# A change to a kernel

A Trainium2 kernel in raw Bass. Each change is traced through the code before it is run; then its result is given, and at the end why.

## The inputs

From the reference program:

~~~python
kernel_name = 'mk_xattn_ffn_d2_seqx_r8_beb0a2'
~~~

The reference program's inputs, by name, type and shape:

~~~text
x: float32 [16, 128, 256]
ctx_512: float32 [16, 128, 64]
L0_ffn_classifier_w: float32 [12, 256]
L0_ffn_e_score_correction_bias: float32 [12]
L0_ffn_gate_w: float32 [8, 128, 256]
L0_ffn_up_w: float32 [8, 128, 256]
L0_ffn_down_w: float32 [8, 256, 128]
L1_xattn_Wq: float32 [2048, 256]
L1_xattn_w_kc_q: float32 [16, 128, 192]
L1_xattn_w_kc_kv: float32 [16, 128, 64]
L1_xattn_W_qr: float32 [16, 192, 64]
L1_xattn_W_kr: float32 [16, 64, 64]
L1_xattn_Wo: float32 [256, 2048]
L1_ffn_w_gate: float32 [1024, 256]
L1_ffn_w_up: float32 [1024, 256]
L1_ffn_w_down: float32 [256, 1024]
~~~

## The kernel

This version passes the check below. Parts that the changes do not touch are left out, as marked.

~~~python
from contextlib import ExitStack
from types import SimpleNamespace
import concourse.bass as bass
import numpy as np
from concourse import mybir
F32 = mybir.dt.float32
F32R = mybir.dt.float32r
BF16 = mybir.dt.bfloat16
U32 = mybir.dt.uint32
ALU = mybir.AluOpType
ACT = mybir.ActivationFunctionType
AX = mybir.AxisListType
B, S, E = 16, 128, 256
CE = 64
EPS = 1e-5
HALVES = E // 128
GROUPS = B // 4
PRODUCTS = ((0, 0), (0, 1), (1, 0))
KV, G, D = 8, 4, 8
# ... lines 20 to 23 left out
VCOLS = KV * (D + 1)
EXPERTS, ZERO, INTER = 8, 4, 128
ROUTES = EXPERTS + ZERO
TOP_SCALE = 1.5
# ... lines 28 to 33 stand in the diff
    engine.wait_ge(semaphore, value)
def inside(n, count):
    return not isinstance(n, int) or 0 <= n < count
def spread(ap, axis, count):
    v = ap.unsqueeze(axis)
    shape = list(v.shape)
    shape[axis] = count
    return v.to_broadcast(shape)
def run_of(ap, j, count=4):
    return ap.rearrange("p (j b) s -> p j b s", b=count)[:, j, :, :]
def load_stage(nc, m, d):
    with ExitStack() as scope:
        sem = lambda name: scope.enter_context(nc.semaphore(name))
# ... lines 47 to 50 left out
        block = scope.enter_context(nc.Block())
        @block.sync
        def _(sp):
            for i in range(4):
                sp.dma_start(m.x[:, 4 * i:4 * i + 4, :], d["x"][:, 4 * i:4 * i + 4, :]).then_inc(x_loaded[i], 16)
            sp.dma_start(m.wraw[:, 0:2048].rearrange("p (k n) -> p k n", k=HALVES), d["gate"]).then_inc(m.experts_loaded, 16)
            sp.dma_start(m.wraw[:, 2048:4096].rearrange("p (k n) -> p k n", k=HALVES), d["up"]).then_inc(m.experts_loaded, 16)
            sp.dma_start(m.wraw[:, 4096:6144].rearrange("p (x n) -> p x n", x=EXPERTS), d["down"]).then_inc(m.experts_loaded, 16)
            sp.dma_start(m.routes_raw[:, :, :], d["routes"]).then_inc(m.experts_loaded, 16)
        @block.scalar
        def _(act):
            act.dma_start(m.ktraw[:, :, :, :], d["ctx_rows"]).then_inc(ctxt_loaded, 16)
            act.dma_start(m.ident[:, :], d["ident"]).then_inc(const_loaded, 16)
            act.dma_start(m.diag[:, :], d["diag"]).then_inc(const_loaded, 16)
            act.dma_start(m.route_bias[:, :], d["route_bias"]).then_inc(const_loaded, 16)
            act.dma_start(m.route_number[:, :], d["route_number"]).then_inc(const_loaded, 16)
            act.dma_start(m.c[:, :, :], d["ctx"]).then_inc(ctx_loaded, 16)
            act.wait_ge(ctxt_loaded, 16)
            for i in range(4):
                act.activation(m.kt[:, 4 * i:4 * i + 4, :, :], m.ktraw[:, 4 * i:4 * i + 4, :, :],
                               ACT.Copy).then_inc(kt_hi, 1)
            act.wait_ge(const_loaded, 64)
            act.activation(m.ident16[:, :], m.ident[:, :], ACT.Copy)
            act.wait_ge(ctx_loaded, 16)
        @block.vector
        def _(dve):
            for i in range(4):
                dve.wait_ge(x_loaded[i], 16)
                for b in range(4 * i, 4 * i + 4):
                    dve.bn_stats(m.parts[:, b, :], m.x[:, b, :]).then_inc(parts_made, 1)
            mean_and_variance(dve, m, parts_made, stats_made)
            for i in range(4):
                dve.wait_ge(kt_hi, i + 1)
                rows = slice(KV4 * D, 2 * KV4 * D)
                dve.tensor_tensor(m.kt[rows, 4 * i:4 * i + 4, :, :], m.ktraw[rows, 4 * i:4 * i + 4, :, :],
                                  m.kt[rows, 4 * i:4 * i + 4, :, :].bitcast(F32), ALU.subtract).then_inc(kt_lo, 1)
        @block.gpsimd
        def _(pool):
            pool.memset(m.minus_half[:, :], -0.5).then_inc(half_made, 1)
            pool.memset(m.eps[:, :], EPS)
            pool.wait_ge(stats_made, B)
            pool.wait_ge(half_made, 1)
            reciprocal_deviation(pool, m, var_made)
# ... lines 94 to 101 left out
def grouped_attention(nc, m):
    scale = float(D) ** -0.5
    with ExitStack() as scope:
        sb = lambda name, shape, dt=F32: scope.enter_context(nc.sbuf_tensor(name, shape, dt))
        sem = lambda name: scope.enter_context(nc.semaphore(name))
# ... lines 107 to 116 left out
        bank = lambda k: m.bank(k)
# ... lines 118 to 120 left out
        w_hi, routes_hi = sem("w_hi"), sem("routes_hi")
# ... lines 122 to 128 left out
        block = scope.enter_context(nc.Block())
# ... lines 130 to 140 left out
        def _(pe):
# ... lines 142 to 201 left out
        def _(act):
# ... lines 203 to 226 left out
        def _(dve):
# ... lines 228 to 274 left out
        def _(pool):
# ... lines 276 to 295 left out
            def split_weights(n):
                raw = m.wraw[:, :].rearrange("p (n c) -> p n c", n=B)
# ... lines 298 to 314 left out
def turn_rows(nc, m, routes=False):
    with ExitStack() as scope:
        sb = lambda name, shape, dt=F32: scope.enter_context(nc.sbuf_tensor(name, shape, dt))
        sem = lambda name: scope.enter_context(nc.semaphore(name))
# ... lines 319 to 325 left out
        block = scope.enter_context(nc.Block())
# ... lines 327 to 332 left out
        def _(pe):
# ... lines 334 to 354 left out
        def _(act):
            def body(j):
                if inside(j, GROUPS):
                    for par in range(2):
                        n = 2 * j + par
                        act.wait_ge(y_turned, n + 1)
                        act.activation(pair(0, n), y_ps[par], ACT.Copy).then_inc(y_hi, 1)
                if routes and inside(j - 1, GROUPS):
                    act.wait_ge(logits_made, j)
                    act.activation(m.logits_t[:, j - 1, :], logit_ps[0:ROUTES, :], ACT.Copy).then_inc(logits_kept, 1)
            steps(act, body)
        @block.vector
        def _(dve):
            def normalise(n, par):
                wait(dve, y_turned, n - 1)
                for b in range(2):
                    dve.tensor_scalar(y[par][:, b, :], m.x[:, 2 * n + b, :], m.mv[:, 2 * n + b, 0:1],
                                      m.rstd[:, 2 * n + b, :], ALU.subtract, ALU.mult).then_inc(y_made, 1)
            def split(n, par):
                dve.wait_ge(y_hi, n + 1)
                dve.tensor_tensor(pair(1, n), y_ps[par], pair(0, n).bitcast(F32), ALU.subtract).then_inc(y_lo, 1)
            def body(j):
                if inside(j, GROUPS):
                    normalise(2 * j, 0)
                if inside(j - 1, GROUPS):
                    split(2 * j - 1, 1)
                if inside(j, GROUPS):
                    normalise(2 * j + 1, 1)
                    split(2 * j, 0)
            steps(dve, body)
def choose_routes(dve, m, r, then):
    big = 1e30
# ... lines 387 to 394 left out
        then(dve.scalar_tensor_tensor(out=r.number[:, :, :], in0=mask[:, :, :], scalar=-2.0 * ROUTES,
                                      in1=spread(m.route_number[:, :], 1, B), op0=ALU.mult, op1=ALU.add))
# ... lines 397 to 402 left out
    then(dve.scalar_tensor_tensor(out=r.e[:, :, :], in0=r.e[:, :, :], scalar=TOP_SCALE, in1=r.first[:, :, :],
                                  op0=ALU.mult, op1=ALU.mult))
def routed_experts(nc, m, d):
    with ExitStack() as scope:
        sb = lambda name, shape, dt=F32: scope.enter_context(nc.sbuf_tensor(name, shape, dt))
        sem = lambda name: scope.enter_context(nc.semaphore(name))
        N = 4 * S
        UNITS = GROUPS * EXPERTS
        LO = 32
        WROWS = LO + EXPERTS
# ... lines 413 to 417 left out
        weights = sb("r_weights", [S, B, WROWS])
        weights_t = sb("r_weights_t", [WROWS, GROUPS, N], F32R)
        select = sb("r_select", [WROWS, EXPERTS, 128], F32R)
        tanh = [sb(f"tanh{i}", [INTER, N]) for i in range(2)]
        gated = [sb(f"gated{i}", [INTER, N]) for i in range(2)]
# ... lines 423 to 431 stand in the diff
        selected, affine, affine_made = sem("selected"), sem("affine"), sem("affine_made")
        w_zero, w_turned, w_hi, w_lo = (sem(n) for n in ("w_zero", "w_turned", "w_hi2", "w_lo2"))
        gate_made, up_made, tanh_made, gated_made, inner_made = (
            sem(n) for n in ("e_gate", "e_up", "e_tanh", "e_gated", "e_inner"))
# ... lines 436 to 441 stand in the diff
                for x in range(EXPERTS):
                    step(EXPERTS * j + x, j, x)
                    if isinstance(j, int) and x == 0:
                        routes()
# ... lines 446 to 452 stand in the diff
            sp.dma_start(m.kv_cos[:, :], d["kv_cos"]).then_inc(m.rope_loaded, 16)
            sp.dma_start(m.kv_sin[:, :], d["kv_sin"]).then_inc(m.rope_loaded, 16)
            sp.dma_start(m.kvt_cos[:, :], d["kvt_cos"]).then_inc(m.rope_loaded, 16)
# ... lines 456 to 469 stand in the diff
                pe.wait_ge(selected, 1)
            def step(u, j, x):
# ... lines 472 to 478 stand in the diff
                                t = pe.matmul(out, w_at(pw, w + k * EXPERTS * INTER + x * INTER, INTER),
                                              run_of(m.yt[:, py, k, :, :], j).rearrange("p b s -> p (b s)"),
# ... lines 481 to 487 stand in the diff
                    pe.wait_ge(h_lo, u - 1)
                    if expert == 0:
                        wait(pe, x_made, j)
                    for q, (ph, pw) in enumerate(PRODUCTS):
                        for s in range(4):
                            t = pe.matmul(down_ps[:, s, :], ht[par][:, ph, s * S:(s + 1) * S],
                                          w_at(pw, 4 * FFN + expert * E, E),
# ... lines 495 to 500 stand in the diff
            t.then_inc(logits_turned, 1)
            steps(pe, step, routes)
        @block.scalar
        def _(act):
# ... lines 505 to 511 stand in the diff
                    act.wait_ge(gate_made, u + 1)
                    wait(act, gated_made, u - 1)
                    act.activation(tanh[par][:, :], gate_ps[par], ACT.Tanh, scale=0.5).then_inc(tanh_made, 1)
                if inside(u - 1, UNITS):
# ... lines 516 to 521 stand in the diff
        @block.vector
        def _(dve):
            count = [0]
            def then(instruction):
                count[0] += 1
                instruction.then_inc(route, 1)
                dve.wait_ge(route, count[0])
# ... lines 529 to 535 stand in the diff
                if inside(u, UNITS):
                    dve.wait_ge(tanh_made, u + 1)
                    wait(dve, inner_made, u - 1)
                    dve.scalar_tensor_tensor(out=gated[par][:, :], in0=tanh[par][:, :], scalar=1.0, in1=gate_ps[par],
                                             op0=ALU.add, op1=ALU.mult).then_inc(gated_made, 1)
                    dve.wait_ge(gated_made, u + 1)
                    dve.wait_ge(up_made, u + 1)
                    wait(dve, h_made, u - 1)
                    dve.scalar_tensor_tensor(out=inner[par][:, :], in0=gated[par][:, :], scalar=0.5, in1=up_ps[par],
                                             op0=ALU.mult, op1=ALU.mult).then_inc(inner_made, 1)
                if inside(u - 1, UNITS):
# ... lines 547 to 562 stand in the diff
            dve.wait_ge(exp_made, 1)
            choose_routes(dve, m, r, then)
            dve.wait_ge(w_zero, 1)
            for rows in (0, LO):
                then(dve.tensor_copy(weights[:, :, rows:rows + EXPERTS], r.e[:, :, 0:EXPERTS]))
            then(dve.tensor_reduce(r.total[:, :], r.e[:, :, EXPERTS:], AX.X, ALU.add))
            assert count[0] == ROUTE_STEPS
            steps(dve, step, routes)
            mean_and_variance(dve, m, parts_made, stats_made)
        @block.gpsimd
        def _(pool):
            pool.memset(weights[:, :, :], 0.0).then_inc(w_zero, 1)
            pool.tensor_tensor(select[:, :, :], spread(m.ident[0:WROWS, 0:EXPERTS], 2, 128),
                               spread(m.ident[0:WROWS, LO:WROWS], 2, 128), ALU.add).then_inc(selected, 1)
            pool.wait_ge(route, ROUTE_STEPS)
            pool.tensor_tensor(factor[:, :], r.total[:, :], m.rstd[:, :, 0], ALU.mult).then_inc(affine, 1)
            pool.wait_ge(affine, 1)
            pool.tensor_tensor(offset[:, :], factor[:, :], m.mv[:, :, 0], ALU.mult).then_inc(affine, 1)
            pool.wait_ge(affine, 2)
            pool.tensor_scalar(factor[:, :], factor[:, :], 1.0, None, ALU.add).then_inc(affine, 1)
            pool.wait_ge(affine, 3)
            pool.tensor_tensor(m.x[:, :, :], m.x[:, :, :], spread(factor[:, :], 2, E), ALU.mult).then_inc(affine, 1)
            pool.wait_ge(affine, 4)
            pool.tensor_tensor(m.x[:, :, :], m.x[:, :, :], spread(offset[:, :], 2, E), ALU.subtract).then_inc(affine_made, 1)
            def step(u, j, x):
                old = 1 - x % 2
                if inside(u, UNITS) and 0 < x < ROTARY_STEPS:
                    pool.wait_ge(rotated, ROTARY_STEPS * j + x)
                if inside(u - 1, UNITS):
# ... lines 592 to 597 stand in the diff
            pool.wait_ge(stats_made, B)
            reciprocal_deviation(pool, m, var_made)
def rotate_context(pool, m, rotated, j, k):
    half = CE // 2
    kvr, kvs, c, kh, kl = (run_of(v[:, :, :], j) for v in (m.kvr, m.kvs, m.c, m.kh, m.kl))
    t, u = run_of(m.ctx_t[:, 0, :, :], j), run_of(m.ctx_t[:, 1, :, :], j)
    if k == 0:
        pool.wait_ge(m.rope_loaded, 96)
        pool.tensor_tensor(kvr, c, spread(m.kv_cos[:, :], 1, 4), ALU.mult)
        pool.tensor_tensor(kvs[:, :, 0:half], c[:, :, half:], spread(m.kv_sin[:, 0:half], 1, 4), ALU.mult)
        step = pool.tensor_tensor(kvs[:, :, half:], c[:, :, 0:half], spread(m.kv_sin[:, half:], 1, 4), ALU.mult)
    elif k == 1:
        step = pool.tensor_tensor(kvr, kvr, kvs, ALU.add)
    elif k == 2:
        step = pool.tensor_tensor(t, t, spread(m.kvt_cos[:, :], 1, 4), ALU.mult)
    elif k == 3:
        step = pool.tensor_tensor(u, u, spread(m.kvt_sin[:, :], 1, 4), ALU.mult)
    elif k == 4:
        step = pool.tensor_tensor(t, t, u, ALU.add)
    elif k == 5:
        step = pool.tensor_copy(kh, t)
    elif k == 6:
        step = pool.tensor_tensor(kl, run_of(m.ctx_t[0:CE, 0, :, :], j), run_of(m.kh[0:CE, :, :], j).bitcast(F32),
                                  ALU.subtract)
    step.then_inc(rotated, 1)
def latent_attention(nc, m, d):
    with ExitStack() as scope:
        sb = lambda name, shape, dt=F32: scope.enter_context(nc.sbuf_tensor(name, shape, dt))
        sem = lambda name: scope.enter_context(nc.semaphore(name))
        STEPS = HEADS * GROUPS
        N = 4 * S
# ... lines 629 to 632 left out
        turned = [sb(f"turned{i}", [CQH, 4, N]) for i in range(2)]
# ... lines 634 to 637 left out
        inverse = [sb(f"l_inverse{i}", [S, 4]) for i in range(2)]
        p = [sb(f"p{i}", [S, 4, S]) for i in range(2)]
        pt = [sb(f"l_pt{i}", [S, N]) for i in range(2)]
        bank = lambda k: m.bank(k)
        big_ps, q_ps, s_ps = [bank(0)[0:CQH, :], bank(1)[0:CQH, :]], bank(2), [bank(3), bank(4)]
        pt_ps, ctx_ps, a_ps, bc_ps = bank(5), bank(6), bank(7), bank(7)
        loaded = [sem(f"l_loaded{i}") for i in range(2)]
        a_made, b_made, c_made = sem("l_a_made"), sem("l_b_made"), sem("l_c_made")
        a_hi, a_lo, b_kept, c_hi, c_lo = (sem(n) for n in ("l_a_hi", "l_a_lo", "l_b_kept", "l_c_hi", "l_c_lo"))
        big = [sem("l_big0"), sem("l_big1")]
# ... lines 648 to 652 left out
        block = scope.enter_context(nc.Block())
# ... lines 654 to 669 left out
        def _(sp):
            def load(h, par):
                wait(sp, c_made, h - 1)
                sp.dma_start(wide[par][:, :], d["wide"][h, :, :]).then_inc(loaded[par], 16)
                sp.dma_start(narrow[par][:, :], d["narrow"][h, :, :]).then_inc(loaded[par], 16)
            load(0, 0)
            load(1, 1)
            with sp.Fori(1, HEADS // 2) as i:
                load(2 * i, 0)
                load(2 * i + 1, 1)
        @block.tensor
        def _(pe):
# ... lines 682 to 696 left out
            def step(n, i, k):
# ... lines 698 to 749 left out
        def _(act):
# ... lines 751 to 760 left out
            def step(n, i, k):
# ... lines 762 to 788 left out
        def _(dve):
# ... lines 790 to 802 left out
            def step(n, i, k):
                par, old = k % 2, 1 - k % 2
                if inside(n, STEPS):
                    dve.wait_ge(big[0], n + 1)
                    wait(dve, narrowed, n - 1)
                    rotate(turned[par][:, 0, :], big_ps[0], m.rope[:, 0, :])
                    rotate(turned[par][:, 1, :], big_ps[0], m.rope[:, 1, :]).then_inc(turned0, 1)
                if inside(n - 3, STEPS):
                    dve.wait_ge(exp_made, n - 2)
                    wait(dve, normed, n - 4)
                    dve.reciprocal(inverse[old][:, :], total[old][:, :]).then_inc(inverted, 1)
                if inside(n, STEPS):
                    dve.wait_ge(big[1], n + 1)
                    rotate(turned[par][:, 2, :], big_ps[1], m.rope[:, 2, :])
                    rotate(turned[par][:, 3, :], big_ps[1], m.rope[:, 3, :]).then_inc(turned1, 1)
# ... lines 818 to 821 left out
                if inside(n - 2, STEPS):
                    dve.wait_ge(scored, n - 1)
                    wait(dve, exp_made, n - 3)
                    dve.tensor_reduce(negmax[par][:, :], s_ps[par].rearrange("s (b l) -> s b l", b=4),
                                      AX.X, ALU.max, negate=True).then_inc(max_made, 1)
            steps(dve, step, prepare)
        @block.gpsimd
        def _(pool):
            def step(n, i, k):
                par, old = k % 2, 1 - k % 2
                if inside(n - 3, STEPS):
                    pool.wait_ge(inverted, n - 2)
                    pool.tensor_tensor(p[old][:, :, :], p[old][:, :, :], spread(inverse[old][:, :], 2, S),
                                       ALU.mult).then_inc(normed, 1)
                if inside(n, STEPS):
                    pool.wait_ge(turned1, n + 1)
                    pool.wait_ge(turned0, n + 1)
                    pool.tensor_tensor(q[par][:, 0, :], turned[par][:, 0, :], turned[par][:, 2, :], ALU.add)
# ... lines 840 to 919 stand in the diff
    UNIT = 2.0 ** -6
    F8 = mybir.dt.float8e4
    with ExitStack() as scope:
        sb = lambda name, shape, dt=F32: scope.enter_context(nc.sbuf_tensor(name, shape, dt))
        sem = lambda name: scope.enter_context(nc.semaphore(name))
        PAIRS = HEADS // 2
        XB, HB = E // MX, FFN // MX
# ... lines 927 to 951 left out
        gate_made, up_made, tanh_made, gated_made, h_made = (
            [sem(f"f_{n}{i}") for i in range(2)] for n in ("gate_made", "up_made", "tanh_made", "gated_made", "h_made"))
# ... lines 954 to 956 left out
        block = scope.enter_context(nc.Block())
# ... lines 958 to 966 left out
        def _(sp):
            def store(n):
                sp.wait_ge(x_made, n + 1)
                sp.dma_start(out[:, n, :], m.x[:, n, :]).then_inc(stored, 16)
            with sp.Fori(0, B) as n:
                store(n)
            sp.wait_ge(stored, 16 * B)
        @block.tensor
        def _(pe):
            def body(n, par):
# ... lines 977 to 991 left out
                if inside(n - 1, B):
                    pe.wait_ge(yq_kept, n)
                    for half in range(2):
                        wait(pe, h_made[half], n - 1)
                        for i, (bank, made) in enumerate(((gate_ps[half], gate_made[half]), (up_ps[half], up_made[half]))):
# ... lines 997 to 1000 left out
                            t.then_inc(made, 1)
# ... lines 1002 to 1015 left out
        def _(act):
            def body(n, par):
                old = 1 - par
                if inside(n, B):
                    wait(act, projected, n - 1)
                    act.activation(cs[par][:, 0, :, :], m.ctxt[:, :, :].rearrange("p k (b s) -> p b k s", s=S)[:, n, :, :],
                                   ACT.Copy).then_inc(cs_hi, 1)
                if inside(n - 1, B):
                    act.wait_ge(yq_turned, n)
                    wait(act, up_made[1], n - 2)
                    act.activation(yqt[old][:, :], y_ps, ACT.Copy).then_inc(yq_kept, 1)
                    for half in range(2):
                        act.wait_ge(gate_made[half], n)
                        wait(act, gated_made[half], n - 1)
                        act.activation(tanh[half][:, :], gate_ps[half], ACT.Tanh, scale=0.5).then_inc(tanh_made[half], 1)
                if inside(n - 2, B):
                    act.wait_ge(hq_turned, n - 1)
                    wait(act, down_made, n - 3)
                    act.activation(hqt[par][:, :], h_ps, ACT.Copy).then_inc(hq_kept, 1)
            steps(act, body)
        @block.vector
        def _(dve):
            def combine(n, par, half):
                dve.wait_ge(tanh_made[half], n + 1)
                wait(dve, h_made[1 - half], n + half)
                dve.scalar_tensor_tensor(out=gated[:, :], in0=tanh[half][:, :], scalar=1.0, in1=gate_ps[half],
                                         op0=ALU.add, op1=ALU.mult).then_inc(gated_made[half], 1)
                dve.wait_ge(gated_made[half], n + 1)
                dve.wait_ge(up_made[half], n + 1)
                if half == 0:
                    wait(dve, h8_made, n - 1)
# ... lines 1047 to 1058 stand in the diff
                old = 1 - par
                blocks = lambda v: v.rearrange("p (n c) -> p n c", c=MX)
                if inside(n - 3, B):
                    dve.wait_ge(down_made, n - 2)
                    dve.tensor_tensor(m.x[:, n - 3, :], m.x[:, n - 3, :], down_ps, ALU.add).then_inc(x_made, 1)
                if inside(n - 2, B):
                    dve.wait_ge(h_made[0], n - 1)
                    dve.wait_ge(h_made[1], n - 1)
                    wait(dve, hq_made, n - 2)
                    scales(h_step, n - 2, hscale, hinverse, h[par][:, :])
                if inside(n, B):
                    dve.wait_ge(projected, n + 1)
                    dve.tensor_tensor(m.x[:, n, :], m.x[:, n, :], proj_ps, ALU.add).then_inc(x_mid, 1)
# ... lines 1072 to 1079 left out
                if inside(n - 2, B):
# ... lines 1081 to 1086 left out
                    dve.tensor_tensor(blocks(hq[par][:, :]), blocks(hc[:, :]), spread(hscale[:, :], 2, MX),
                                      ALU.mult).then_inc(hq_made, 1)
                if inside(n - 1, B):
                    combine(n - 1, old, 1)
                if inside(n, B):
# ... lines 1092 to 1094 left out
                    dve.tensor_scalar(y[:, :].rearrange("s (k g d) -> s g k d", k=KV, g=G),
                                      m.x[:, n, :].rearrange("s (g k d) -> s g k d", k=KV, g=G),
                                      mv[par][:, 0:1], rstd[par][:, :], ALU.subtract, ALU.mult).then_inc(y_made, 1)
# ... lines 1098 to 1100 left out
                    dve.tensor_tensor(blocks(y8[:, :]), blocks(y[:, :]), spread(yinverse[:, :], 2, MX),
                                      ALU.mult, saturate=False).then_inc(y_made, 1)
# ... lines 1103 to 1107 left out
                    dve.tensor_tensor(blocks(yq[par][:, :]), blocks(yc[:, :]), spread(yscale[:, :], 2, MX),
                                      ALU.mult).then_inc(yq_made, 1)
            steps(dve, body)
        @block.gpsimd
        def _(pool):
            def body(n, par):
                if inside(n, B):
                    pool.wait_ge(cs_hi, n + 1)
                    pool.tensor_tensor(cs[par][:, 1, :, :], m.ctxt[:, :, :].rearrange("p k (b s) -> p b k s", s=S)[:, n, :, :],
                                       cs[par][:, 0, :, :].bitcast(F32), ALU.subtract).then_inc(cs_lo, 1)
                if inside(n - 2, B):
                    pool.wait_ge(h_step, 6 * (n - 1))
                    wait(pool, hc_made, n - 2)
                    pool.tensor_tensor(m.pool_pause[:, :], m.minus_half[:, 0:1], m.minus_half[:, 0:1], ALU.add)
                    pool.tensor_tensor(h8[:, :].rearrange("p (n c) -> p n c", c=MX),
                                       h[par][:, :].rearrange("p (n c) -> p n c", c=MX),
                                       spread(hinverse[:, :], 2, MX), ALU.mult, saturate=False).then_inc(h8_made, 1)
                if inside(n, B):
                    pool.wait_ge(stats_made, n + 1)
                    wait(pool, yq_made, n - 1)
                    pool.tensor_tensor(var[par][:, :], mv[par][:, 1:2], m.eps[:, :], ALU.add).then_inc(var_made, 1)
                    pool.wait_ge(var_made, 2 * n + 1)
                    pool.tensor_tensor(rstd[par][:, :], var[par][:, :], m.minus_half[:, 0:1], ALU.pow).then_inc(var_made, 1)
            steps(pool, body)
class Memory:
    def __init__(self, nc, scope):
        sb = lambda name, shape, dt=F32: scope.enter_context(nc.sbuf_tensor(name, shape, dt))
# ... lines 1135 to 1145 left out
        self.routes_raw = sb("routes_raw", [128, HALVES, ROUTES])
        self.routes = sb("routes", [128, 2, HALVES, ROUTES], F32R)
        self.experts_loaded = scope.enter_context(nc.semaphore("experts_loaded"))
        self.kv_cos, self.kv_sin = sb("kv_cos", [S, CE]), sb("kv_sin", [S, CE])
        self.kvt_cos, self.kvt_sin = sb("kvt_cos", [2 * CE, S]), sb("kvt_sin", [2 * CE, S])
        self.rope, self.kvr = sb("rope", [CQH, 4, S]), sb("kvr", [S, B, CE])
        self.kh, self.kl = sb("kh", [2 * CE, B, S], F32R), sb("kl", [CE, B, S], F32R)
# ... lines 1153 to 1158 stand in the diff
        return self.ps[:, k, :] if k < 6 else self.ps16[:, k - 6, :].bitcast(F32)
def program(nc, d, out):
    with ExitStack() as scope:
        m = Memory(nc, scope)
        with ExitStack() as experts:
            m.wsplit = experts.enter_context(nc.sbuf_tensor("wsplit", [128, 2, 6144], F32R))
            with ExitStack() as first:
                sb = lambda name, shape, dt=F32: first.enter_context(nc.sbuf_tensor(name, shape, dt))
# ... lines 1167 to 1172 left out
            m.yt = experts.enter_context(nc.sbuf_tensor("yt_experts", [128, 2, HALVES, B, S], F32R))
            turn_rows(nc, m, routes=True)
            with ExitStack() as context:
                m.ctx_t = context.enter_context(nc.sbuf_tensor("ctx_t", [2 * CE, 2, B, S], F32))
                m.kvs = context.enter_context(nc.sbuf_tensor("kvs", [S, B, CE], F32))
                routed_experts(nc, m, d)
        m.wc = scope.enter_context(nc.sbuf_tensor("wc", [128, 2, HEADS // 2, E], F32R))
        m.ctxt = scope.enter_context(nc.sbuf_tensor("ctxt", [128, HEADS // 2, B * S], F32))
        with ExitStack() as latent:
# ... lines 1182 to 1189 stand in the diff
    angle = np.arange(S, dtype=np.float32)[:, None] * inverse[None, :].astype(np.float32)
    return (np.repeat(f(angle.astype(np.float64)).astype(np.float32), 2, axis=1) for f in (np.sin, np.cos))
def shape_constants():
    diag = np.zeros((AROWS, 2, KV4), np.float32)
# ... lines 1194 to 1196 left out
    for half in range(2):
# ... lines 1198 to 1207 left out
def grouped(a, axis):
    shape = a.shape
    a = a.reshape(shape[:axis] + (KV, G, D) + shape[axis + 1:])
    return np.swapaxes(a, axis, axis + 1).reshape(shape)
def ungrouped(a):
    return np.swapaxes(a.reshape(a.shape[:-1] + (G, KV, D)), -3, -2).reshape(a.shape)
def laid_out(inputs):
    arrays = {n: np.asarray(a) for n, a in inputs.items()}
# ... lines 1216 to 1222 left out
    d["down"] = grouped(arrays["L0_ffn_down_w"], 1).transpose(2, 0, 1)
    d["routes"] = grouped(arrays["L0_ffn_classifier_w"], 1).reshape(ROUTES, HALVES, 128).transpose(2, 1, 0)
    d["route_bias"] = np.broadcast_to(arrays["L0_ffn_e_score_correction_bias"], (S, ROUTES))
    heads = lambda name: arrays[f"L1_xattn_{name}"]
    wq = grouped(heads("Wq"), 1).reshape(HEADS, KDIM, E)
    wo = grouped(heads("Wo"), 0).reshape(E, HEADS, KDIM).transpose(1, 2, 0)
    d["wide"] = np.concatenate([wq, heads("w_kc_q"), heads("w_kc_kv"), wo], axis=2)
    wkr = heads("W_kr").transpose(0, 2, 1)
    d["narrow"] = np.concatenate([heads("W_qr").transpose(0, 2, 1), wkr, wkr], axis=2)
# ... lines 1232 to 1247 stand in the diff
    out = nc.dram_tensor("out", (S, B, E), F32, kind="ExternalOutput").ap()
    program(nc, d, out)
    result = run_bass_kernel_spmd(nc, [arrays], core_ids=[0])
    return np.ascontiguousarray(ungrouped(result.results[0]["out"]).transpose(1, 0, 2))
~~~

## The check

Each version is built for the chip and then run in the instruction-level simulator with its race detector on. The run must end, and the outputs must be finite and agree with the reference within bounds. A version can fail by a data race, a semaphore race, a deadlock, NaN or inf, wrong values, a read of memory that it has not written, or a refusal by the build. The simulator fills memory that was never written with NaN and refuses most reads of bytes that still belong to an earlier tile.

## Change 1, to the kernel above

~~~diff
--- before.py
+++ after.py
@@ -28,6 +28,8 @@
 ROUTE_STEPS, ROTARY_STEPS = 21, 7
 HEADS, CQ, CQH, KDIM = 16, 192, 96, 128
 FFN, MX = 1024, 32
+EXPONENT = 0x7F800000
+CHUNK, MX_STEPS = 3 * 128, 11
 def wait(engine, semaphore, value):
     if isinstance(value, int) and value <= 0:
         return
@@ -423,9 +425,13 @@
         inner = [sb(f"inner{i}", [INTER, N]) for i in range(2)]
         h = [sb(f"h{i}", [INTER, N]) for i in range(2)]
         ht = [sb(f"ht{i}", [INTER, 2, N], F32R) for i in range(2)]
+        raw = [sb(f"mx_raw{i}", [128, 2, CHUNK]) for i in range(2)]
+        power, shifted = sb("mx_power", [128, CHUNK]), sb("mx_shifted", [128, CHUNK])
+        quantised = [sb(f"mx_quantised{i}", [128, CHUNK], BF16) for i in range(2)]
+        scale, inverse = sb("mx_scale", [128, CHUNK // MX]), sb("mx_inverse", [128, CHUNK // MX])
         gate_ps, up_ps = [m.bank(0), m.bank(2)], [m.bank(1), m.bank(3)]
         down_ps = m.ps[:, 4:6, :].rearrange("s c (b e) -> s (c b) e", b=2)
-        weight_ps = [m.bank(6), m.bank(7)]
+        weight_ps, mx_ps = m.bank(6), m.ps16[:, 1, 0:CHUNK]
         logit_ps = m.bank(7)[:, 0:B * ROUTES].rearrange("s (b r) -> s b r", b=B)
         w_at = lambda part, c, width: m.wsplit[:, part, c:c + width]
         logits_turned, route, centred, exp_made = sem("logits_turned"), sem("route"), sem("centred"), sem("route_exp")
@@ -436,6 +442,9 @@
         weight_spread, h_made, h_hi, h_lo, down_made = (sem(n) for n in ("e_weight", "e_h", "e_h_hi", "e_h_lo", "e_down"))
         x_made, parts_made, stats_made, var_made = (sem(n) for n in ("e_x", "e_parts", "e_stats", "e_var"))
         rotated = sem("rotated")
+        mx_loaded = [sem(f"mx_loaded{i}") for i in range(2)]
+        mx_step, mx_divided, mx_made, mx_turned, mx_kept = (
+            sem(f"mx_{n}") for n in ("step", "divided", "made", "turned", "kept"))
         block = scope.enter_context(nc.Block())
         def steps(engine, step, routes=lambda: None):
             def group(j):
@@ -446,7 +455,7 @@
             group(0)
             with engine.Fori(1, GROUPS) as j:
                 group(j)
-            for x in range(2):
+            for x in range(3):
                 step(UNITS + x, GROUPS, x)
         @block.sync
         def _(sp):
@@ -456,14 +465,22 @@
             sp.dma_start(m.kvt_sin[:, :], d["kvt_sin"]).then_inc(m.rope_loaded, 16)
             sp.dma_start(m.ctx_t[:, :, :, :], d["ctx_t"]).then_inc(m.rope_loaded, 16)
             sp.dma_start(m.rope[:, :, :], d["rope"]).then_inc(m.rope_loaded, 16)
+            def load(c2, j, buf):
+                wait(sp, mx_made, 2 * c2 - 2)
+                sp.dma_start(raw[buf][:, :, :], d["mx"][c2, :, :, :]).then_inc(mx_loaded[buf], 16)
+            load(0, 0, 0)
+            load(1, 0, 1)
+            with sp.Fori(1, GROUPS) as j:
+                load(2 * j, j, 0)
+                load(2 * j + 1, j, 1)
         @block.tensor
         def _(pe):
             def routes():
                 pe.wait_ge(route, ROUTE_STEPS)
                 for g in range(GROUPS):
-                    wait(pe, w_lo, g - 1)
+                    wait(pe, w_lo, g)
                     for s in range(4):
-                        t = pe.transpose(weight_ps[g % 2][0:WROWS, s * S:(s + 1) * S], weights[:, 4 * g + s, :],
+                        t = pe.transpose(weight_ps[0:WROWS, s * S:(s + 1) * S], weights[:, 4 * g + s, :],
                                          m.ident[:, :])
                     t.then_inc(w_turned, 1)
                 pe.wait_ge(w_lo, GROUPS)
@@ -472,7 +489,7 @@
                 par, old = x % 2, 1 - x % 2
                 if inside(u, UNITS):
                     wait(pe, inner_made, u - 1)
-                    wait(pe, h_made, u - 2)
+                    wait(pe, h_made, u - 1)
                     for w, out, made in ((0, gate_ps[par], gate_made), (2 * FFN, up_ps[par], up_made)):
                         for k in range(HALVES):
                             for q, (pw, py) in enumerate(PRODUCTS):
@@ -481,7 +498,7 @@
                                               start=(k == 0 and q == 0), stop=(k == HALVES - 1 and q == 2))
                         t.then_inc(made, 1)
                 if inside(u - 1, UNITS):
-                    pe.matmul(weight_ps[old], select[:, (x - 1) % EXPERTS, :],
+                    pe.matmul(weight_ps, select[:, (x - 1) % EXPERTS, :],
                               weights_t[:, j if x else j - 1, :], start=True, stop=True).then_inc(weight_spread, 1)
                 if inside(u - 2, UNITS):
                     expert = (x - 2) % EXPERTS
@@ -495,6 +512,14 @@
                                           start=(expert == 0 and q == 0 and s % 2 == 0),
                                           stop=(expert == EXPERTS - 1 and q == 2 and s % 2 == 1))
                     t.then_inc(down_made, 1)
+                if x % 2 == 0 and inside(u - 2, UNITS):
+                    c = 4 * j + x // 2
+                    pe.wait_ge(mx_made, c)
+                    wait(pe, mx_kept, c - 1)
+                    for i in range(3):
+                        t = pe.transpose(mx_ps[:, i * 128:(i + 1) * 128],
+                                         quantised[(x // 2 - 1) % 2][:, i * 128:(i + 1) * 128], m.ident16[:, :])
+                    t.then_inc(mx_turned, 1)
             for b in range(B):
                 t = pe.transpose(logit_ps[:, b, :], m.logits_t[:, b // 4, (b % 4) * S:(b % 4 + 1) * S],
                                  m.ident[0:ROUTES, 0:ROUTES])
@@ -505,7 +530,7 @@
             def routes():
                 for g in range(GROUPS):
                     act.wait_ge(w_turned, g + 1)
-                    act.activation(weights_t[:, g, :], weight_ps[g % 2][0:WROWS, :], ACT.Copy).then_inc(w_hi, 1)
+                    act.activation(weights_t[:, g, :], weight_ps[0:WROWS, :], ACT.Copy).then_inc(w_hi, 1)
             def step(u, j, x):
                 par, old = x % 2, 1 - x % 2
                 if inside(u, UNITS):
@@ -516,6 +541,11 @@
                     act.wait_ge(h_made, u)
                     wait(act, down_made, u - 2)
                     act.activation(ht[old][:, 0, :], h[old][:, :], ACT.Copy).then_inc(h_hi, 1)
+                if x % 2 == 0 and inside(u - 2, UNITS):
+                    c = 4 * j + x // 2
+                    act.wait_ge(mx_turned, c)
+                    act.activation(m.wq[:, :, :].rearrange("p i (c n) -> p c i n", n=128)[:, c - 1, :, :],
+                                   mx_ps.rearrange("p (i n) -> p i n", i=3), ACT.Copy).then_inc(mx_kept, 1)
             act.wait_ge(centred, 1)
             act.activation(r.e[:, :, :], r.biased[:, :, :], ACT.Exp).then_inc(exp_made, 1)
             steps(act, step, routes)
@@ -529,7 +559,7 @@
             def routes():
                 for g in range(GROUPS):
                     dve.wait_ge(w_hi, g + 1)
-                    dve.tensor_tensor(weights_t[LO:, g, :], weight_ps[g % 2][LO:WROWS, :],
+                    dve.tensor_tensor(weights_t[LO:, g, :], weight_ps[LO:WROWS, :],
                                       weights_t[LO:, g, :].bitcast(F32), ALU.subtract).then_inc(w_lo, 1)
             def step(u, j, x):
                 par, old = x % 2, 1 - x % 2
@@ -547,16 +577,44 @@
                     dve.wait_ge(weight_spread, u)
                     dve.wait_ge(inner_made, u)
                     wait(dve, h_lo, u - 2)
-                    dve.tensor_tensor(h[old][:, :], inner[old][:, :], weight_ps[old], ALU.mult).then_inc(h_made, 1)
+                    dve.tensor_tensor(h[old][:, :], inner[old][:, :], weight_ps, ALU.mult).then_inc(h_made, 1)
+                if inside(u, UNITS):
+                    (quantise if x % 2 else block_powers)(u, j, x)
                 if x == 1 and inside(j - 1, GROUPS):
                     dve.wait_ge(down_made, u - 1)
                     dve.wait_ge(affine_made, 1)
                     group = run_of(m.x[:, :, :], j - 1)
                     dve.tensor_tensor(group, group, down_ps, ALU.add).then_inc(x_made, 1)
+                if x == (4 if inside(j, GROUPS) else 2) and inside(j - 1, GROUPS):
                     dve.wait_ge(x_made, j)
                     carry(dve, m)
                     for s in range(4):
                         dve.bn_stats(m.parts[:, 4 * (j - 1) + s, :], m.x[:, 4 * (j - 1) + s, :]).then_inc(parts_made, 1)
+            def mx_then(instruction, c, k, before):
+                instruction.then_inc(mx_step, 1)
+                dve.wait_ge(mx_step, MX_STEPS * c + before + k)
+            def block_powers(u, j, x):
+                c, buf = 4 * j + x // 2, (x // 4) % 2
+                if x % 4 == 0:
+                    dve.wait_ge(mx_loaded[buf], 16 * (j + 1))
+                wait(dve, mx_made, c)
+                then = lambda k, instruction: mx_then(instruction, c, k, 0)
+                w = raw[buf][:, (x // 2) % 2, :]
+                then(1, dve.tensor_reduce(scale[:, :], w.rearrange("p (n c) -> p n c", c=MX), AX.X, ALU.max,
+                                          apply_absolute_value=True))
+                block_scale(dve, then, scale[:, :], inverse[:, :], 1.0)
+            def quantise(u, j, x):
+                c, w = 4 * j + x // 2, raw[(x // 4) % 2][:, (x // 2) % 2, :]
+                then = lambda k, instruction: mx_then(instruction, c, k, 6)
+                big = 1.5 * 2.0 ** 22
+                dve.wait_ge(mx_divided, c + 1)
+                then(1, dve.tensor_scalar(power[:, :].bitcast(U32), w.bitcast(U32), EXPONENT, None, ALU.bitwise_and))
+                then(2, dve.tensor_scalar(power[:, :], power[:, :], 1.0, None, ALU.max))
+                then(3, dve.scalar_tensor_tensor(out=shifted[:, :], in0=power[:, :], scalar=big, in1=w,
+                                                 op0=ALU.mult, op1=ALU.add))
+                then(4, dve.scalar_tensor_tensor(out=w, in0=power[:, :], scalar=-big, in1=shifted[:, :],
+                                                 op0=ALU.mult, op1=ALU.add))
+                then(5, dve.tensor_scalar(w, w, 6.0, -6.0, ALU.min, ALU.max))
             dve.wait_ge(logits_turned, 1)
             then(dve.tensor_reduce(r.total[:, :], logit_ps, AX.X, ALU.max))
             dve.tensor_tensor(r.biased[:, :, :], logit_ps, spread(r.total[:, :], 2, ROUTES), ALU.subtract).then_inc(centred, 1)
@@ -592,6 +650,16 @@
                     pool.wait_ge(h_hi, u)
                     pool.tensor_tensor(ht[old][:, 1, :], h[old][:, :], ht[old][:, 0, :].bitcast(F32),
                                        ALU.subtract).then_inc(h_lo, 1)
+                if inside(u, UNITS):
+                    c, chunk = 4 * j + x // 2, raw[(x // 4) % 2][:, (x // 2) % 2, :].rearrange("p (n c) -> p n c", c=MX)
+                    if x % 2 == 0:
+                        pool.wait_ge(mx_step, MX_STEPS * c + 6)
+                        pool.tensor_tensor(chunk, chunk, spread(inverse[:, :], 2, MX), ALU.mult).then_inc(mx_divided, 1)
+                    else:
+                        pool.wait_ge(mx_step, MX_STEPS * (c + 1))
+                        wait(pool, mx_turned, c - 1)
+                        pool.tensor_tensor(quantised[(x // 2) % 2][:, :].rearrange("p (n c) -> p n c", c=MX), chunk,
+                                           spread(scale[:, :], 2, MX), ALU.mult).then_inc(mx_made, 1)
                 if inside(u, UNITS) and x < ROTARY_STEPS:
                     rotate_context(pool, m, rotated, j, x)
             steps(pool, step)
@@ -840,80 +908,12 @@
                     pool.tensor_tensor(q[par][:, 1, :], turned[par][:, 1, :], turned[par][:, 3, :],
                                        ALU.add).then_inc(q_made, 1)
             steps(pool, step, lambda h, i, par: None)
-EXPONENT = 0x7F800000
-def quantise_weights(nc, m, d):
-    with ExitStack() as scope:
-        sb = lambda name, shape, dt=F32: scope.enter_context(nc.sbuf_tensor(name, shape, dt))
-        sem = lambda name: scope.enter_context(nc.semaphore(name))
-        CHUNK, BLOCKS = 2048, 2048 // MX
-        raw = sb("w_raw", [128, 3, CHUNK])
-        power = sb("w_power", [128, CHUNK])
-        shifted = sb("w_shifted", [128, CHUNK])
-        quantised = sb("w_quantised", [128, 3, CHUNK], BF16)
-        scale, inverse = sb("w_scale", [128, BLOCKS]), sb("w_inverse", [128, BLOCKS])
-        turned_ps = [m.ps16[:, i, :] for i in range(2)]
-        loaded, step, made, turned, kept = (sem(n) for n in ("w_loaded", "w_step", "w_made", "w_turned", "w_kept"))
-        block = scope.enter_context(nc.Block())
-        @block.sync
-        def _(sp):
-            for i, name in enumerate(("mx_gate", "mx_up", "mx_down")):
-                sp.dma_start(raw[:, i, :], d[name]).then_inc(loaded, 16)
-        @block.vector
-        def _(dve):
-            count = [0]
-            def then(instruction):
-                count[0] += 1
-                instruction.then_inc(step, 1)
-                dve.wait_ge(step, count[0])
-            dve.wait_ge(loaded, 48)
-            for i in range(3):
-                w = raw[:, i, :]
-                blocks = lambda v: v.rearrange("p (n c) -> p n c", c=MX)
-                if i:
-                    dve.wait_ge(made, i)
-                then(dve.tensor_reduce(scale[:, :], blocks(w), AX.X, ALU.max, apply_absolute_value=True))
-                block_scale(dve, then, scale[:, :], inverse[:, :], 1.0)
-                then(dve.tensor_tensor(blocks(w), blocks(w), spread(inverse[:, :], 2, MX), ALU.mult))
-                then(dve.tensor_scalar(power[:, :].bitcast(U32), w.bitcast(U32), EXPONENT, None, ALU.bitwise_and))
-                then(dve.tensor_scalar(power[:, :], power[:, :], 1.0, None, ALU.max))
-                big = 1.5 * 2.0 ** 22
-                then(dve.scalar_tensor_tensor(out=shifted[:, :], in0=power[:, :], scalar=big, in1=w,
-                                              op0=ALU.mult, op1=ALU.add))
-                then(dve.scalar_tensor_tensor(out=w, in0=power[:, :], scalar=-big, in1=shifted[:, :],
-                                              op0=ALU.mult, op1=ALU.add))
-                then(dve.tensor_scalar(w, w, 6.0, -6.0, ALU.min, ALU.max))
-                dve.tensor_tensor(blocks(quantised[:, i, :]), blocks(w), spread(scale[:, :], 2, MX),
-                                  ALU.mult).then_inc(made, 1)
-        @block.tensor
-        def _(pe):
-            n = 0
-            for i, (tiles, width) in enumerate(((8, 256), (8, 256), (2, 1024))):
-                pe.wait_ge(made, i + 1)
-                for c in range(width // 128):
-                    for half in range(max(1, tiles // 8)):
-                        if n >= 2:
-                            pe.wait_ge(kept, n - 1)
-                        for t in range(tiles):
-                            x = pe.transpose(turned_ps[n % 2][:, t * 128:(t + 1) * 128],
-                                             quantised[:, i, t * width + c * 128:t * width + (c + 1) * 128],
-                                             m.ident16[:, :])
-                        x.then_inc(turned, 1)
-                        n += 1
-        @block.scalar
-        def _(act):
-            n = 0
-            for i, (tiles, width) in enumerate(((8, 256), (8, 256), (2, 1024))):
-                for c in range(width // 128):
-                    act.wait_ge(turned, n + 1)
-                    act.activation(m.wq[:, i, c * tiles * 128:(c + 1) * tiles * 128],
-                                   turned_ps[n % 2][:, 0:tiles * 128], ACT.Copy).then_inc(kept, 1)
-                    n += 1
 def block_scale(dve, then, scale, inverse, unit):
-    then(dve.tensor_scalar(scale, scale, 2.0 ** -120, None, ALU.max))
-    then(dve.tensor_scalar(scale.bitcast(U32), scale.bitcast(U32), EXPONENT, None, ALU.bitwise_and))
-    then(dve.reciprocal(inverse, scale))
-    then(dve.tensor_scalar(inverse, inverse, 4.0 * unit, None, ALU.mult))
-    then(dve.tensor_scalar(scale, scale, 0.25 / unit, None, ALU.mult))
+    then(2, dve.tensor_scalar(scale, scale, 2.0 ** -120, None, ALU.max))
+    then(3, dve.tensor_scalar(scale.bitcast(U32), scale.bitcast(U32), EXPONENT, None, ALU.bitwise_and))
+    then(4, dve.reciprocal(inverse, scale))
+    then(5, dve.tensor_scalar(inverse, inverse, 4.0 * unit, None, ALU.mult))
+    then(6, dve.tensor_scalar(scale, scale, 0.25 / unit, None, ALU.mult))
 def carry(dve, m):
     dve.memset(m.pause[:, :], 0.0)
 def feed_forward(nc, m, out):
@@ -1047,12 +1047,10 @@
                 dve.scalar_tensor_tensor(out=h[par][:, half * 512:(half + 1) * 512], in0=gated[:, :], scalar=0.5,
                                          in1=up_ps[half], op0=ALU.mult, op1=ALU.mult).then_inc(h_made[half], 1)
             def scales(semaphore, n, scale, inverse, data):
-                count = [0]
-                def then(instruction):
-                    count[0] += 1
+                def then(k, instruction):
                     instruction.then_inc(semaphore, 1)
-                    dve.wait_ge(semaphore, 6 * n + count[0])
-                then(dve.tensor_reduce(scale[:, :], data.rearrange("p (n c) -> p n c", c=MX), AX.X, ALU.max,
+                    dve.wait_ge(semaphore, 6 * n + k)
+                then(1, dve.tensor_reduce(scale[:, :], data.rearrange("p (n c) -> p n c", c=MX), AX.X, ALU.max,
                                        apply_absolute_value=True))
                 block_scale(dve, then, scale[:, :], inverse[:, :], UNIT)
             def body(n, par):
@@ -1153,6 +1151,7 @@
         self.rope_loaded = scope.enter_context(nc.semaphore("rope_loaded"))
         self.pause, self.pool_pause, self.eps = sb("pause", [S, 1]), sb("pool_pause", [S, 1]), sb("eps", [S, 1])
         self.ident16 = sb("ident16", [128, 128], BF16)
+        self.wq = sb("wq", [128, 3, 2048], BF16)
         self.ps = scope.enter_context(nc.psum_tensor("ps", [128, 6, 512], F32))
         self.ps16 = scope.enter_context(nc.psum_tensor("ps16", [128, 2, 1024], BF16))
     def bank(self, k):
@@ -1182,8 +1181,6 @@
             m.yt = latent.enter_context(nc.sbuf_tensor("yt_all", [128, 2, HALVES, B, S], F32R))
             turn_rows(nc, m)
             latent_attention(nc, m, d)
-        m.wq = scope.enter_context(nc.sbuf_tensor("wq", [128, 3, 2048], BF16))
-        quantise_weights(nc, m, d)
         feed_forward(nc, m, out)
 def rotary(dim):
     inverse = np.float32(1.0) / np.float32(10000.0) ** (np.arange(0, dim, 2, dtype=np.float32) / np.float32(dim))
@@ -1232,16 +1229,20 @@
     t = ctx.transpose(2, 0, 1)
     swapped = np.concatenate([t[CE // 2:], t[:CE // 2]])
     d["ctx_t"] = np.stack([np.concatenate([t, t]), np.concatenate([swapped, swapped])], axis=1)
-    for name in ("gate", "up"):
-        d[f"mx_{name}"] = arrays[f"L1_ffn_w_{name}"].reshape(8, 128, E).transpose(1, 0, 2).reshape(128, 2048)
-    w = grouped(arrays["L1_ffn_w_down"], 0)
-    d["mx_down"] = w.reshape(HALVES, 128, FFN).transpose(1, 0, 2).reshape(128, 2048)
+    tiles = []
+    for name in ("gate", "up", "down"):
+        w = arrays[f"L1_ffn_w_{name}"]
+        w = grouped(w, 0) if name == "down" else w
+        w = w.reshape(w.shape[0] // 128, 128, w.shape[1] // 128, 128).transpose(2, 0, 1, 3)
+        tiles.append(w.reshape(8, 2, 128, 128))
+    d["mx"] = np.stack(tiles, axis=3).transpose(0, 2, 1, 3, 4).reshape(8, 128, 2, CHUNK)
     d.update(shape_constants())
     return {n: np.ascontiguousarray(a) for n, a in d.items()}
 def kernel(**inputs):
     import concourse.bacc as bacc
     from concourse.bass_utils import run_bass_kernel_spmd
-    nc = bacc.Bacc("TRN2", target_bir_lowering=False, num_devices=1)
+    nc = bacc.Bacc("TRN2", target_bir_lowering=False, num_devices=1,
+                   dynamic_dma_scratch_size=4096)
     arrays = {f"in_{n}": a for n, a in laid_out(inputs).items()}
     d = {n[3:]: nc.dram_tensor(n, a.shape, mybir.dt.from_np(a.dtype), kind="ExternalInput").ap()
          for n, a in arrays.items()}
~~~

### Trace

**Step 1, the hunks in order.**
- Constants: adds `EXPONENT`, `CHUNK` = 384, `MX_STEPS` = 11.
- `routed_experts` buffers: adds `raw`, `power`, `shifted`, `quantised`, `scale`, `inverse`. `weight_ps` shrinks from banks 6 and 7 to bank 6, and `mx_ps` takes bank 7, as bf16.
- Semaphores: `mx_loaded[2]`, `mx_step`, `mx_divided`, `mx_made`, `mx_turned`, `mx_kept`.
- `steps`: the tail has three trips (u = 32, 33, 34).
- SP: eight loads of `d["mx"]`.
- PE: route transposes wait `w_lo` g; gate/up waits `h_made` u-1; one `weight_ps`; three bf16 transposes on even x.
- ACT: routes read bank 6, and turned chunks are copied into `m.wq`.
- DVE: `h` reads bank 6; `block_powers` and `quantise` are added; `bn_stats` moves to x == 4, or x == 2 in the tail.
- Pool: division, and the final product.
- `quantise_weights` is removed; `block_scale` passes a step number to `then`; `scales` follows.
- `wq` moves to `Memory`; the host builds `mx`; DMA scratch becomes 4096.

**Step 2, chunk loads.** `load(c2)` waits `mx_made` 2*c2-2. Loads 0 and 1 have no wait. Load 2 refills buffer 0 and waits 2, so chunks 0 and 1 are finished. Load 7 waits 12, so chunks 10 and 11, which lived in buffer 1, are finished. DVE waits 16*(j+1) on its buffer's own semaphore. A later load on that semaphore starts only after chunks of the earlier load were consumed, so the 16s cannot mix.

**Step 3, DVE and Pool counts.** Chunk c = 4j + x//2. `block_powers` makes steps 11c+1 to 11c+6, and `quantise` makes 11c+7 to 11c+11. Chunk 0: Pool waits 6, divides, `mx_divided` = 1, DVE waits 1 and reaches 11, Pool waits 11 and makes `mx_made` 1. Chunk 15: Pool waits 171, then 176. `scale` is overwritten for chunk c only after `wait(dve, mx_made, c)`. `inverse` is overwritten after that too. `w` is written by DVE between Pool's two uses, ordered by those two semaphores.

**Step 4, transposes.** At u = 2 (x = 2), c = 1: PE waits `mx_made` 1 and reads `quantised[0]`. At x = 0 the index is (-1)%2 = 1, the odd last chunk of the earlier group. In the tail, u = 32 gives c = 16 and turns chunk 15; u = 34 fails `inside(32, 32)`. Pool rewrites a `quantised` buffer for chunk c after `mx_turned` c-1, which covers chunk c-2. PE rewrites bank 7 after `mx_kept` c-1. The bf16 output matches its input dtype, as the Trainium skill's PSUM page requires for a transpose, and runs are even and aligned.

**Step 5, bank 7 against `logit_ps`.** DVE reads `logit_ps` before `route` reaches 21, and PE passes `pe.wait_ge(route, ROUTE_STEPS)` after step 0, before the first transpose at u = 2. Ordered.

**Step 6, route use of bank 6.** PE waits `w_lo` g before transposing group g. For g = 1, `w_lo` 1 means DVE has read group 0, and that read followed `w_hi` 1 from ACT. The final `pe.wait_ge(w_lo, GROUPS)` frees bank 6 for unit 0.

**Step 7, bank 6 in the expert loop.** The spread for unit u-1 is issued in PE step u and overwrites unit u-2's. DVE's read of unit u-2 increments `h_made` to u-1. PE step 2 waits `h_made` 1, which covers unit 0 before unit 1 is spread. Step 16 waits 15, and step 31 waits 30, covering unit 29 before unit 30 is spread. These all sit under `if inside(u, UNITS)`.

**Step 8, does the wait exist in the tail?** At u = 32, `inside(32, 32)` is false, so neither `wait(pe, h_made, u - 1)` nor `wait(pe, inner_made, u - 1)` is emitted. `inside(31, 32)` is true, so `pe.matmul(weight_ps, select[...])` writes unit 31 with no wait in front. It needs `h_made` 31.

What has PE already waited for? In step 31: `inner_made` 30 and `h_made` 30, then, for unit 29's down product, `pe.wait_ge(h_lo, u - 1)` = 30. That chain reaches only `h` of unit 29. Step 31 has odd x = 7, so no mx wait follows; `expert` is 5, so no `x_made` wait either. The wait on `h_lo` 31 in step 32 stands after the spread, as do the mx waits.

**Step 9, the other side.** DVE step 31 waits `weight_spread` 31 and then reads `weight_ps` for unit 30, raising `h_made` to 31. That wait orders the read after PE's spread of unit 30, but not before PE's spread of unit 31. With two banks, unit 31 used the bank of unit 29, and `h_lo` 30 covered it. With one bank the cover is one unit short. Both accesses touch all partitions of bank 6.

The timing does not hide it. Once `h_made` 30 fires in DVE step 30, DVE still runs six waited `block_powers` instructions, then both `scalar_tensor_tensor` instructions of step 31, before it reads bank 6. PE meanwhile can finish step 31 and issue the spread. The PSUM page warns that a TensorE write and a VectorE read on one bank and quadrant need a semaphore.

**Step 10, possible earlier deadlock.** PE step 2 needs `mx_made` 1, which needs DVE step 1 and Pool step 1. Of PE's work, those need only what stands before step 2: the logit and route transposes and the gate, up and spread of steps 0 and 1. In the steady state PE step u waits on a chunk finished in step u-1 of the others, whose inputs precede it. No cycle appears. `bn_stats` at tail x = 2 waits `x_made` 4, produced at x = 1.

**Step 11, operands and space.** `m.ident16` is written in the load stage. The `then` of both `block_scale` callers takes k. Pool touches no PSUM. The full SBUF total cannot be formed because many allocations are left out; scratch gives back 12 KiB, which equals the size of `wq`. The expert stage also gains about 10.6 KiB of its own buffers, some risk of refusal. The host `mx` array reshapes to [8, 128, 2, 384], matching `raw`.

**Step 12, weighing.** The unordered pair of step 8 exists on every schedule: PE's spread of unit 31 into bank 6 against DVE's read for unit 30. It may also spoil values, but the race detector meets it first. A space refusal is only possible. The forecast is a data race at the tail of the expert loop.

Verdict before the run: it fails with a data race (chance of passing: 5 in 100).

### Result

The version failed with a data race.

~~~text
PsumBankConflict: PSUM bank conflict (core 0): DVE READ(ps16) and the earlier PE WRITE(ps16) both use PSUM bank 6, partitions 0-31, and nothing orders them: the earlier instruction is PE instruction #1549 and engine DVE is only synchronized with PE instructions through #1536.
Prior Instruction I-2432 :  PE Matmult out=[dt.float32@ps16_set:[[1024, 128], [1, 512]]] in=[dt.float32r@r_weights_t_set+1536:[[2048, 40], [1, 512]], dt.float32r@r_select_set+896:[[1024, 40], [1, 128]]] start_tensor_calc=True stop_tensor_calc=True tile_size=(64, 128) tile_position=(0, 0)  update:S[e_weight]++1
Current Instruction I-3250 : DVE TensorTensor wait:S[e_h_lo]>=R[DVE_tmp_3059] out=[dt.float32@h0_set:[[512, 128], [1, 512]]] in=[dt.float32@inner0_set:[[512, 128], [1, 512]], dt.float32@ps16_set:[[1024, 128], [1, 512]]] op=AluOpType.mult  update:S[e_h]++1
~~~

## Trying a fix

Steps 8 and 9 found this fault. PE #1549, with `select` offset 896 and `weights_t` offset 1536, spreads expert 7 of group 3, unit 31, into bank 6. The DVE read is unit 30's, and PE lacks `h_made` 31. The spread's own arm needs that wait.

~~~diff
--- before.py
+++ after.py
@@ -499,4 +499,5 @@
                         t.then_inc(made, 1)
                 if inside(u - 1, UNITS):
+                    wait(pe, h_made, u - 1)
                     pe.matmul(weight_ps, select[:, (x - 1) % EXPERTS, :],
                               weights_t[:, j if x else j - 1, :], start=True, stop=True).then_inc(weight_spread, 1)
~~~

At u = 32 PE now waits `h_made` 31, so DVE's read for unit 30 precedes the spread of unit 31. DVE reaches 31 from `weight_spread` 31, `inner_made` 31 and `h_lo` 29, all supplied before that spread, so no cycle forms. Earlier steps only repeat a wait already met. The build fitted the memory. The remaining risk is a hidden fault in the tail or in the feed-forward stage's use of `m.wq`; the tile order agrees with the removed code. Chance of passing: 88 in 100.

The patched version passed the check.

The run confirms that `h_made` 31 before the last spread clears the conflict, and that neither a deadlock nor a later fault follows in the simulator; the patched version was not run on a chip. It cures the fault. In steps 1 to 31 the added wait repeats the one before the gate product and adds no order, and at u = 32 it gives up only the unsafe overlap. The change otherwise stays whole.

## Why change 1 failed

The rule, from the Trainium skill's PSUM page, is that a TensorE write and a VectorE read of one bank and quadrant must be ordered. Before the change the tail lacked the wait too, but unit 31 used unit 29's bank, and `h_lo` 30 covered that read.

The page says overlap raises `PSUM_COLLISION` with mostly wrong reads. An early overwrite would also give unit 30 the weights of unit 31, so a chip can be harmed (not run).

The trace in hindsight. The forecast was right, and by the right cause. Steps 8 and 9 decided it, and step 7's counts (1, 15, 30) and step 3's 171 and 176 recount correctly.

Step 11 rested on left-out allocations for space: 12288 bytes of `wq` against the scratch saving, plus 10848 bytes of new buffers. The patched version's pass settles that doubt for the build. It also settles the doubt about a deadlock in step 10 for the simulator.

To carry over. When a double-buffered PSUM bank is made single and its release wait tightened by one unit, check the drain trips: a wait guarded by `inside(u, UNITS)` vanishes there while a write guarded by `inside(u - 1, UNITS)` is still issued.
